# A change to a kernel

A Trainium2 kernel in raw Bass. Each change is traced through the code before it is run; then its result is given, and at the end why.

## The inputs

From the reference program:

~~~python
kernel_name = 'mk_recurrent_d2_jaxref_r8_5f2796'
~~~

The reference program's inputs, by name, type and shape:

~~~text
L0_attn_x: float32 [8, 512, 128]
L0_attn_down_w: float32 [128, 64]
L0_attn_down_b: float32 [64]
L0_attn_up_w: float32 [64, 128]
L0_attn_up_b: float32 [128]
L0_attn_norm1_w: float32 [64]
L0_attn_norm2_w: float32 [128]
L0_attn_qkv1_w: float32 [32, 96]
L0_attn_qkv1_b: float32 [96]
L0_attn_proj1_w: float32 [32, 32]
L0_attn_proj1_b: float32 [32]
L0_attn_rpb1: float32 [19, 8]
L0_attn_qkv2_w: float32 [32, 96]
L0_attn_qkv2_b: float32 [96]
L0_attn_proj2_w: float32 [32, 32]
L0_attn_proj2_b: float32 [32]
L0_attn_rpb2: float32 [39, 8]
L0_attn_ffn_w1: float32 [128, 256]
L0_attn_ffn_b1: float32 [256]
L0_attn_ffn_w2: float32 [256, 128]
L0_attn_ffn_b2: float32 [128]
L0_ffn_gate_w: float32 [8, 128]
L0_ffn_gate_b: float32 [8]
L0_ffn_w1: float32 [8, 256, 128]
L0_ffn_b1: float32 [8, 256]
L0_ffn_w3: float32 [8, 256, 128]
L0_ffn_b3: float32 [8, 256]
L0_ffn_w2: float32 [8, 128, 128]
L0_ffn_b2: float32 [8, 128]
L0_ffn_sw1: float32 [256, 128]
L0_ffn_sb1: float32 [256]
L0_ffn_sw3: float32 [256, 128]
L0_ffn_sb3: float32 [256]
L0_ffn_sw2: float32 [128, 128]
L0_ffn_sb2: float32 [128]
L1_attn_wq: float32 [128, 128]
L1_attn_wk: float32 [128, 128]
L1_attn_wv: float32 [128, 128]
L1_attn_wo: float32 [128, 128]
L1_attn_pope_bias: float32 [16, 8]
L1_ffn_ln_weight: float32 [128]
L1_ffn_router_w: float32 [128, 8]
L1_ffn_w1: float32 [8, 128, 352]
L1_ffn_w3: float32 [8, 128, 352]
L1_ffn_w2: float32 [8, 352, 128]
~~~

## The kernel

This version passes the check below. Parts that the changes do not touch are left out, as marked.

~~~python
from contextlib import ExitStack
import numpy as np
import concourse.bass as bass
from concourse import mybir
F32 = mybir.dt.float32
F32R = mybir.dt.float32r
ALU = mybir.AluOpType
ACT = mybir.ActivationFunctionType
AX = mybir.AxisListType
B, T, D = 8, 512, 128
NT = T // 128
E = 8
WIN = (10, 20)
# ... lines 14 to 19 left out
CHUNK_AT = {2: (0, 3), 3: (3, 7), 4: (7, 10)}
S_AT = (0, NWIN[0] * WIN[0] ** 2)
S_W = S_AT[1] + NWIN[1] * WIN[1] ** 2
H1, HD1 = 16, 8
# ... lines 24 to 49 stand in the diff
        def sb(name, shape, dt=F32):
            return ctx.enter_context(nc.sbuf_tensor(name, shape, dt))
        sem = {n: ctx.enter_context(nc.semaphore(n)) for n in " ".join(COUNTED.values()).split()}
        numbers = sorted(s.num for s in sem.values())
        counted = range(numbers[0], numbers[-1] + 1)
        assert len(counted) == len(numbers)
# ... lines 56 to 65 left out
        stacked, max_stacked, arrived = sem["stacked"], sem["max_stacked"], sem["arrived"]
        stored = ctx.enter_context(nc.semaphore("stored"))
        IDENT = sb("IDENT", [128, 128])
        HEADSUM = sb("HEADSUM", [128, 128])
        REV = sb("REV", [128, E])
# ... lines 71 to 94 left out
        SB0D = sb("SB0D", [128, 128])
# ... lines 96 to 103 left out
        W1D = sb("W1D", [128, E, NCH, 128])
# ... lines 105 to 115 left out
        SC = sb("SC", [128, 4100])
# ... lines 117 to 119 left out
        H = sb("H", [128, NT, 128])
        HT = sb("HT", [128, T])
        G = sb("G", [128, 2, 512])
        S0 = sb("S0", [128, NT, 128])
        RT = sb("RT", [128, 8, NT, E])
        RS = sb("RS", [128, 6, NT])
        CW = sb("CW", [128, NT, E])
        UL = sb("UL", [128, 2, 2, 512])
        TH = sb("TH", [128, 2, 512])
        A4 = sb("A4", [128, 4, 512])
        ACC = sb("ACC", [128, NT, 128])
        XRH = sb("XRH", [128, T], F32R)
# ... lines 132 to 155 stand in the diff
            eng.wait_ge(released, i + 1)
        block = ctx.enter_context(nc.Block())
        @block.sync
        def _(sp):
            x_t = A["x"].rearrange("(b t p) d -> b p t d", b=B, t=NT)
            y_t = A["y"].rearrange("(b t p) d -> b p t d", b=B, t=NT)
            sp.sem_inc(stored, 16)
            sp.dma_start(XIN[:], x_t[0]).then_inc(x_loaded, 16)
            n = [0]
            def small(dst, src):
                sp.dma_start(dst, src).then_inc(small_loaded, 16)
                n[0] += 1
            small(IDENT[:], A["ident"])
# ... lines 169 to 177 left out
            for r in range(2):
                small(WQKV[32 * r:32 * r + 32, r, :], A[f"qkv{r + 1}_w"])
                small(PROJB[32 * r:32 * r + 32, :], A[f"proj{r + 1}_b"])
                for g in range(4):
                    rows = slice(32 * g, 32 * g + 32)
                    small(QKVB[rows, r, :], A[f"qkv{r + 1}_b"])
# ... lines 184 to 210 left out
            def one_pass(i, last):
# ... lines 212 to 214 left out
                for comp in range(4):
                    if comp == 0:
                        sp.wait_ge(sem["hi"], 1)
                        sp.wait_ge(sem["lo"], 1)
                    dst = (QS, KS)[comp // 2]
                    for r, low in enumerate(((0, 0, 1), (0, 1, 0))[comp // 2]):
                        src = EF if low else EH
                        for par in range(2):
                            row = 64 * par + 16 * r + 8 * (comp % 2)
                            sp.dma_start(dst[row:row + 8, :, :].bitcast(F32),
                                         src[64 * par:64 * par + 64, comp, :]).then_inc(stacked, 16)
                sp.wait_ge(sem["m2"], 2)
# ... lines 227 to 232 left out
                sp.dma_start(y_t[i], S0[:]).then_inc(stored, 16)
# ... lines 234 to 239 left out
            sp.wait_ge(stored, 16 * (B + 1))
        @block.tensor
        def _(pe):
            def signal(ins, name):
                ins.then_inc(sem[name], 1)
            def transposes(i, src, rows, bank):
                for t in range(NT):
                    ins = pe.transpose(PS[0:rows, bank, 128 * t:128 * t + 128], src[:, t, :], IDENT[:])
                signal(ins, "tp")
            def tok_matmul(bank, width, lhs, rhs, name):
# ... lines 250 to 252 left out
                signal(ins, name)
# ... lines 254 to 258 left out
            def layer0(i):
                pe.wait_ge(sem["xn"], 1)
                transposes(i, XN, 128, 4)
                pe.wait_ge(sem["evac"], 1)
                tok_matmul(5, 64, XNT, DOWN[:], "down")
                tok_matmul(7, E, XNT, GATEW[:], "logits")
                for k in range(E + 3):
                    if k <= E:
                        for pair, ready, used in ((0, "gpair", "gused"), (1, "lpair", "lused")):
# ... lines 268 to 271 left out
                                                start=True, stop=True)
                            signal(ins, ready)
                    if k >= 2:
# ... lines 275 to 281 stand in the diff
                        for t in range(NT):
                            out = PS[:, 6, 128 * t:128 * t + 128]
                            if shared:
                                pe.matmul(out, CWT[:, 128 * t:128 * t + 128], B0D[:], start=True, stop=False)
                            ins = pe.matmul(out, AA[:, e % 2, 128 * t:128 * t + 128], W0D[:, e, :],
                                            start=not shared, stop=True)
                        signal(ins, "y")
                    attention0(i, k)
                pe.wait_ge(sem["gelu"], 2)
# ... lines 291 to 294 left out
                signal(ins, "ffn2")
            def attention0(i, k):
# ... lines 297 to 299 left out
                if k == 1:
                    pe.wait_ge(sem["evac"], 2)
# ... lines 302 to 309 left out
                    pe.wait_ge(sem["cw"], 1)
# ... lines 311 to 313 left out
                if k in CHUNK_AT:
                    for c in range(*CHUNK_AT[k]):
# ... lines 316 to 320 left out
                        else:
                            pe.wait_ge(sem["qkv_sb"], 2)
# ... lines 323 to 335 left out
                if k == 8:
                    pe.wait_ge(sem["ppT"], 1)
                    tok_matmul(5, 128, PPT, UPW[:], "up")
                if k == 9:
                    pe.wait_ge(sem["h"], 1)
                    transposes(i, H, 128, 4)
                if k == 10:
                    pe.wait_ge(sem["evac"], 3)
                    for c in range(2):
                        signal(pe.matmul(PS[:, 5 - c, :], FW1[:, 128 * c:128 * c + 128], HT[:],
                                         start=True, stop=True), "ffn1")
            def scores_for_max(i, h, half):
                n = 2 * h + half
                if n >= 2:
                    pe.wait_ge(sem["mx"], n - 1)
                rows = slice(64 * (h % 2), 64 * (h % 2) + SROWS)
                for s in range(2):
                    t = 2 * half + s
                    ins = pe.matmul(PS[:, 2 * half + s, :], QS[rows, h // 2, 128 * t:128 * t + 128],
                                    KS[rows, h // 2, :], start=True, stop=True)
                signal(ins, "mpair")
            def ff_pair(i, c):
                e, (f, m) = c // NCH, FCH[c % NCH]
                if c:
                    pe.wait_ge(sem["fused"], c)
                for s in range(2):
                    for n, (w, x) in enumerate(((W1H, XRH), (W1H, XRL), (W1L, XRH))):
                        ins = pe.matmul(PS[0:m, 4 + s, :], w[:, e, s, f:f + m], x[:], start=n == 0, stop=n == 2)
                signal(ins, "fpair")
# ... lines 365 to 371 stand in the diff
                                        A4[0:m, (NCH * e + c) % 4, 128 * t:128 * t + 128], W1D[0:m, e, c, :],
                                        start=c == 0 and t == 0, stop=c == NCH - 1 and t == NT - 1,
                                        skip_group_check=True)
                signal(ins, "y1")
            def layer1(i):
# ... lines 377 to 379 left out
                transposes(i, H, 128, 1)
                pe.wait_ge(sem["evac"], 4)
                for n in range(2):
                    signal(pe.matmul(PS[:, 2 + n, :], WATT[:, n, :], XNT[:], start=True, stop=True), "qk")
                tok_matmul(4, 128, XNT, WATT[:, 2, :], "v")
                pe.wait_ge(sem["evac"], 5)
# ... lines 386 to 435 stand in the diff
            with pe.Fori(0, B) as i:
                layer0(i)
                layer1(i)
                end_pass(pe, i)
        @block.scalar
        def _(act):
            def go(name, *a, **k):
                act.activation(*a, **k).then_inc(sem[name], 1)
            for n in range(2):
                act.wait_ge(stage_loaded, 32 * (n + 1))
                act.activation(W1H[:, 4 * n:4 * n + 4], STAGE, ACT.Copy).then_inc(setup_act, 1)
# ... lines 447 to 451 left out
            def layer0(i):
                act.wait_ge(sem["tp"], 1)
                go("evac", XNT[:], PS[:, 4, :], ACT.Copy)
                for k in range(E + 3):
                    if k <= E:
                        for s, (ready, used, done) in enumerate((("gpair", "gused", "h3g"), ("lpair", "lused", "h3l"))):
                            act.wait_ge(sem[ready], k + 1)
                            if k:
                                act.wait_ge(sem[used], k)
                            go(done, H3[:, s, :], PS[:, 2 * s + 1, :], ACT.Identity, bias=B0[:, k, 2 * s + 1:2 * s + 2])
# ... lines 462 to 469 stand in the diff
                    act.activation(XIT[:, 0:T], PS[0:64, 4, :], ACT.Copy, scale=N1W[:, 0:1])
                    go("evac", XIT[:, PADT:PADT + SHIFT[1]], PS[0:64, 4, 0:SHIFT[1]], ACT.Copy, scale=N1W[:, 0:1])
                    act.wait_ge(sem["lsub"], 1)
                    go("lexp", RT[:, 1], RT[:, 0], ACT.Exp)
                if k == 1:
                    for r in range(2):
                        act.wait_ge(sem["qkv"], r + 1)
                        for c in range(3):
                            ins = act.activation(QKV[r][:, c, :], PS[:, 5 - r, c * GRP[r]:(c + 1) * GRP[r]],
# ... lines 479 to 485 stand in the diff
                    s = SC[:, S_AT[r]:S_AT[r] + GRP[r] * WIN[r]]
                    go("wexp", s, s, ACT.Exp)
                if k == 7:
                    act.wait_ge(sem["proj"], 1)
                    go("ppT", PPT, PS[0:64, 4, :], ACT.Identity, bias=PROJB[:, 0:1])
# ... lines 491 to 493 left out
                if k == 9:
                    act.wait_ge(sem["tp"], 3)
                    go("evac", HT[:], PS[:, 4, :], ACT.Copy, scale=N2W[:, 0:1])
                if k == 10:
                    for c in range(2):
                        act.wait_ge(sem["ffn1"], c + 1)
                        go("gelu", G[:, c, :], PS[:, 5 - c, :], ACT.Gelu, bias=FB1[:, c:c + 1])
            def square_sums():
                for t in range(NT):
                    ins = act.activation(H[:, t, :], X1[:, t, :], ACT.Square, accum_out=SQ[:, t:t + 1])
                ins.then_inc(sem["sqs"], 1)
            def layer1(i):
                act.wait_ge(sem["acc"], E + 1)
                go("silu", TH[:, 0, :], ACC[:].rearrange("p t f -> p (t f)"), ACT.Tanh, scale=0.5)
                act.wait_ge(sem["xn"], 2)
                square_sums()
                act.wait_ge(sem["tp"], 4)
                go("evac", XNT[:], PS[:, 0, :], ACT.Copy)
                act.wait_ge(sem["tp"], 5)
                go("evac", HT[:], PS[:, 1, :], ACT.Copy, scale=LNW[:, 0:1])
                for n in range(2):
                    act.wait_ge(sem["qk"], n + 1)
                    go("qabs", AA[:, n, :], PS[:, 2 + n, :], ACT.Abs)
                for n in range(2):
                    act.wait_ge(sem["qabs"], n + 1)
                    go("qexp", AA[:, n, :], AA[:, n, :], ACT.Exp, scale=-1.0)
                for n in range(2):
# ... lines 521 to 541 stand in the diff
                act.wait_ge(sem["acc1"], E)
                go("silu", TH[:, 0, :], ACC[:].rearrange("p t f -> p (t f)"), ACT.Tanh, scale=0.5)
            with act.Fori(0, B) as i:
# ... lines 545 to 548 left out
        def _(pool):
            n = [0]
            def init(ins):
                n[0] += 1
                ins.then_inc(setup_pool, 1)
                pool.wait_ge(setup_pool, n[0])
            pool.memset(WQKV[:], 0.0).then_inc(zeroed, 1)
            pool.wait_ge(zeroed, 1)
            pool.memset(PROJ[:], 0.0).then_inc(zeroed, 1)
            pool.wait_ge(zeroed, 2)
            init(pool.memset(NHALF[:], -0.5))
# ... lines 560 to 566 stand in the diff
                w, s = WIN[r], SHIFT[r]
                init(pool.memset(MASK[r][96:128, 0:w - s, w - s:w], -100.0))
                init(pool.memset(MASK[r][96:128, w - s:w, 0:w - s], -100.0))
            pool.wait_ge(small_loaded, 16 * SMALL)
            for r in range(2):
                w = WIN[r]
                for q in range(w):
                    init(pool.tensor_copy(BIAS[r][:, q, :], RPB[r][:, w - 1 - q:2 * w - 1 - q]))
            assert n[0] == SETUP_P, n[0]
            pool.wait_ge(setup, SETUP_V)
            done = {}
            def go(name, ins):
                done[name] = done.get(name, 0) + 1
                ins.then_inc(sem[name], 1)
                pool.wait_ge(sem[name], done[name])
            def rsqrt(i, k, src, scale, eps):
                go("pstep", pool.tensor_scalar(VAR[:], src, scale, eps, ALU.mult, ALU.add))
                go("rstd", pool.tensor_tensor(RSTD[:], VAR[:], NHALF[:], ALU.pow))
            def layer0(i):
                pool.wait_ge(sem["stats"], 1)
                rsqrt(i, 1, MV[:, :, 1], 1.0, 1e-5)
                pool.wait_ge(sem["xn"], 1)
                go("xb", pool.tensor_tensor(X1[:], XN[:], bc(UPB[:], [128, NT, 128], 1), ALU.add))
                pool.wait_ge(sem["xi_sq"], 1)
# ... lines 591 to 602 stand in the diff
                        if k == k_sub:
                            pool.wait_ge(sem["wmax"], r + 1)
                            go("wsub", pool.tensor_tensor(s, s, bc(WM[r][:], [128, GRP[r], w], 2), ALU.subtract))
                        if k == k_pv:
# ... lines 607 to 609 left out
                            go("wpv", pool.tensor_tensor(s, s, bc(v, [128, NWIN[r], w, w], 2), ALU.mult))
                    if k == 8:
                        pool.wait_ge(sem["sqs"], 1)
                        rsqrt(i, 3, SQ[:], 1.0 / 128, 1e-6)
                    if k == 9:
                        pool.wait_ge(sem["h"], 1)
                        go("xb", pool.tensor_tensor(X1[:], X1[:], bc(FB2[:], [128, NT, 128], 1), ALU.add))
            def layer1(i):
                pool.wait_ge(sem["stats"], 2)
                rsqrt(i, 4, MV[:, :, 1], 1.0, 1e-5)
                pool.wait_ge(sem["sqs"], 2)
                rsqrt(i, 5, SQ[:], 1.0 / 128, 1e-5)
# ... lines 622 to 627 stand in the diff
                pool.wait_ge(sem["out"], 1)
                pool.wait_ge(arrived, 4)
                pool.sem_clear(counted)
                pool.sem_inc(released, 1)
        @block.vector
        def _(dve):
            count = [0]
            def go(name, ins):
                ins.then_inc(sem[name], 1)
            def step(i, ins):
                count[0] += 1
                ins.then_inc(sem["step"], 1)
                dve.wait_ge(sem["step"], count[0])
            n = [0]
            def init(ins):
                n[0] += 1
                ins.then_inc(setup, 1)
                dve.wait_ge(setup, n[0])
            for half in range(2):
                dve.wait_ge(setup_act, half + 1)
                hi = W1H[:, 4 * half:4 * half + 4]
                init(dve.tensor_tensor(W1L[:, 4 * half:4 * half + 4], STAGE, hi.bitcast(F32), ALU.subtract))
                if half == 0:
                    init(dve.memset(PB[:, 5:6], 0.0))
            dve.wait_ge(small_loaded, 16 * SMALL)
            pi = float(np.pi)
            init(dve.tensor_scalar(PB[:, 0:1], POPEB[:], 0.0, -2.0 * pi, ALU.min, ALU.max))
            init(dve.tensor_scalar(PB[:, 1:2], PB[:, 0:1], pi, 0.5, ALU.add, ALU.mult))
            init(dve.scalar_tensor_tensor(PB[:, 2:3], PB[:, 1:2], -1.0, PB[:, 1:2], ALU.mult, ALU.min))
            init(dve.tensor_scalar(PB[:, 2:3], PB[:, 2:3], pi / 2, None, ALU.add))
            assert n[0] == SETUP_H
            dve.wait_ge(setup_act, SETUP_A)
            init(dve.scalar_tensor_tensor(PB[:, 0:1], PB[:, 3:4], 2.0, PB[:, 4:5], ALU.mult, ALU.mult))
            init(dve.scalar_tensor_tensor(PB[:, 1:2], PB[:, 3:4], 2.0, PB[:, 3:4], ALU.mult, ALU.mult))
            init(dve.tensor_scalar(PB[:, 1:2], PB[:, 1:2], 1.0, None, ALU.subtract))
            init(dve.tensor_scalar(PB[:, 2:3], PB[:, 0:1], -1.0, None, ALU.mult))
            for m, (first, second) in enumerate(((0, 0), (1, 2))):
                init(dve.tensor_scalar(TRIG[:, 2 + m, :], TRIG[:, m, :], PB[:, 1:2], None, ALU.mult))
                init(dve.scalar_tensor_tensor(TRIG[:, 2 + m, :], TRIG[:, 1 - m, :], PB[:, second:second + 1],
                                              TRIG[:, 2 + m, :], ALU.mult, ALU.add))
            init(dve.tensor_scalar(QKVB[:, :, 0:1], QKVB[:, :, 0:1], 0.5, None, ALU.mult))
            assert n[0] == SETUP_V, n[0]
            dve.wait_ge(setup_pool, SETUP_P)
            dve.wait_ge(moe_loaded, 16 * 5)
            def layernorm(i, k, src, dst):
                for t in range(NT):
                    ins = dve.bn_stats(STAT[:, t, :], src[:, t, :])
                step(i, ins)
# ... lines 676 to 678 left out
                dve.wait_ge(sem["stats"], k)
                dve.wait_ge(sem["rstd"], 3 * k - 2)
                for t in range(NT):
# ... lines 682 to 693 stand in the diff
                step(i, dve.tensor_tensor(RT[:, 1], RT[:, 1], bc(RS[:, 2], s4, 2), ALU.mult))
                key = 1
                if biased:
                    key = 2
                    step(i, dve.tensor_tensor(RT[:, 2], RT[:, 1], bc(GATEB[:], s4, 1), ALU.add))
                for pick in range(2):
                    hot = RT[:, 3 + pick]
                    step(i, dve.tensor_reduce(RS[:, 3], RT[:, key], AX.X, ALU.max))
                    step(i, dve.tensor_tensor(hot, RT[:, key], bc(RS[:, 3], s4, 2), ALU.is_equal))
                    step(i, dve.tensor_tensor(hot, hot, bc(REV[:], s4, 1), ALU.mult))
                    step(i, dve.tensor_reduce(RS[:, 3], hot, AX.X, ALU.max))
                    step(i, dve.tensor_tensor(hot, hot, bc(RS[:, 3], s4, 2), ALU.is_equal))
                    if pick == 0:
# ... lines 707 to 713 stand in the diff
                layernorm(i, 1, XIN, XN)
                for k in range(E + 3):
                    if k <= E:
                        for s, (pair, h3, used) in enumerate((("gpair", "h3g", "gused"), ("lpair", "h3l", "lused"))):
                            dve.wait_ge(sem[pair], k + 1)
                            dve.wait_ge(sem[h3], k + 1)
                            if k >= 2:
# ... lines 721 to 749 stand in the diff
                step(i, dve.scalar_tensor_tensor(ACC[:], ACC[:], 0.5, S0[:], ALU.mult, ALU.mult))
                go("layer0", dve.tensor_tensor(XA[:], ACC[:], XIN[:], ALU.add))
                dve.wait_ge(sem["layer0"], 1)
            def attention0(i, k):
                if k == 0:
                    dve.wait_ge(sem["down"], 1)
                    step(i, dve.tensor_tensor(XI[:], ntok(PS[:, 5, 0:256]), bc(DOWNB[:], [128, NT, 64], 1), ALU.add))
                    step(i, dve.tensor_tensor(H[:, :, 0:64], XI[:], XI[:], ALU.mult))
# ... lines 758 to 764 stand in the diff
                        dve.wait_ge(sem["qkv_sb"], 2)
                    for c in range(first, last + 2):
                        if c < last:
# ... lines 768 to 770 left out
                            if c >= 2:
                                dve.wait_ge(sem["S"], c - 1)
                            dst = G[:, c % 2, 0:m * WIN[r] ** 2].rearrange("p (w q k) -> p w q k", w=m, q=WIN[r])
                            go("prod", dve.tensor_tensor(dst, bc(q, full, 3), bc(kk, full, 2), ALU.mult))
                        if c - 2 >= first:
                            r, w, m = CHUNKS[c - 2]
                            a = WIN[r] ** 2
                            dve.wait_ge(sem["S"], c - 1)
                            dst = SC[:, S_AT[r] + w * a:S_AT[r] + (w + m) * a].rearrange("p (w a) -> p w a", w=m)
                            src = PS[:, 4 + c % 2, 0:m * a].rearrange("p (w a) -> p w a", w=m)
                            bias = BIAS[r][:].rearrange("p q k -> p (q k)")
                            go("S_sb", dve.tensor_tensor(dst, src, bc(bias, [128, m, a], 1), ALU.add))
                            dve.wait_ge(sem["S_sb"], c - 1)
                if k in (2, 4):
                    r = k // 2 - 1
                    w, lastw = WIN[r], (PADT // WIN[r] - 1) % NWIN[r]
                    s = SC[96:128, S_AT[r] + lastw * w * w:S_AT[r] + (lastw + 1) * w * w]
                    step(i, dve.tensor_tensor(s, s, MASK[r][96:128].rearrange("p q k -> p (q k)"), ALU.add))
                    s = SC[:, S_AT[r]:S_AT[r] + GRP[r] * w].rearrange("p (n k) -> p n k", k=w)
                    go("wmax", dve.tensor_reduce(WM[r][:], s, AX.X, ALU.max))
                if k in (4, 6):
                    r = k // 2 - 2
                    s = SC[:, S_AT[r]:S_AT[r] + GRP[r] * WIN[r]].rearrange("p (n k) -> p n k", k=WIN[r])
                    dve.wait_ge(sem["wexp"], r + 1)
                    go("wsum", dve.tensor_reduce(WM[r][:], s, AX.X, ALU.add))
                    dve.wait_ge(sem["wsum"], r + 1)
                    step(i, dve.reciprocal(WM[r][:], WM[r][:]))
                if k in (5, 7):
                    r = k // 2 - 2
                    s = SC[:, S_AT[r]:S_AT[r] + GRP[r] * WIN[r]].rearrange("p (n k) -> p n k", k=WIN[r])
                    dve.wait_ge(sem["wpv"], r + 1)
                    step(i, dve.tensor_reduce(WO[r][:], s, AX.X, ALU.add))
                    go("wout", dve.tensor_tensor(WO[r][:], WO[r][:], WM[r][:], ALU.mult))
                if k == 8:
                    dve.wait_ge(sem["up"], 1)
                    dve.wait_ge(sem["xb"], 1)
                    go("x1", dve.tensor_tensor(X1[:], ntok(PS[:, 5, :]), X1[:], ALU.add))
                    dve.wait_ge(sem["x1"], 1)
                    dve.wait_ge(sem["rstd"], 3)
                    go("h", dve.tensor_tensor(H[:], X1[:], bc(RSTD[:], [128, NT, 128], 2), ALU.mult))
            def chunk(i, c):
                m = FCH[c % NCH][1]
# ... lines 813 to 833 stand in the diff
            def layer1(i):
                layernorm(i, 2, XA, X1)
# ... lines 836 to 841 stand in the diff
                for n in range(2):
                    dve.wait_ge(sem["mag"], n + 1)
                    go("emb_cos", dve.tensor_tensor(EF[:, 2 * n, :], TH[:, n, :], TRIG[:, 2 * n, :], ALU.mult))
                dve.wait_ge(sem["emb_cos"], 2)
                dve.wait_ge(sem["emb_sin"], 2)
# ... lines 847 to 882 stand in the diff
                step(i, dve.scalar_tensor_tensor(ACC[:], ACC[:], 0.5, ntok(PS[:, 1, :]), ALU.mult, ALU.mult))
                go("out", dve.tensor_tensor(S0[:], ACC[:], XA[:], ALU.add))
            with dve.Fori(0, B) as i:
# ... lines 886 to 892 stand in the diff
    g = {n: np.asarray(v) for n, v in inputs.items()}
    dense = np.ascontiguousarray
    w1 = np.concatenate([g["L0_ffn_w1"], g["L0_ffn_sw1"][None]])
# ... lines 896 to 901 left out
    order = np.array([(2 * j + par) * HD1 + d for par in range(2) for d in range(HD1) for j in range(8)])
    watt = np.stack([g["L1_attn_wq"].T[:, order], g["L1_attn_wk"].T[:, order],
                     g["L1_attn_wv"].T, g["L1_attn_wo"].T], 1)
    inv = np.float32(10000.0) ** (-(np.arange(HD1, dtype=np.float32) / np.float32(HD1)))
    freq = np.arange(T, dtype=np.float32)[None, :] * inv.astype(np.float32)[:, None]
    freq = freq[order % HD1].astype(np.float64)
    trig = np.stack([np.cos(freq), np.sin(freq)], 1).astype(np.float32)
    arrays = {
# ... lines 910 to 912 left out
        "rev": np.tile(np.arange(E, 0, -1, dtype=np.float32), (128, 1)),
# ... lines 914 to 927 left out
    ins, aps = {}, {}
# ... lines 929 to 935 left out
~~~

## The check

Each version is built for the chip and then run in the instruction-level simulator with its race detector on. The run must end, and the outputs must be finite and agree with the reference within bounds. A version can fail by a data race, a semaphore race, a deadlock, NaN or inf, wrong values, a read of memory that it has not written, or a refusal by the build. The simulator fills memory that was never written with NaN and refuses most reads of bytes that still belong to an earlier tile. The race detector takes semaphore waits and drains, with what follows from them, as order. Queue order serves between TensorE's matmuls and transposes, except in the row-tile case below; on another engine it does not order a compute instruction's write after an earlier compute instruction's read, whatever the distance. It also counts as data races, when nothing orders them, two engines on one PSUM bank and 32-partition quadrant, reads included; two matmuls from different row tiles of one tiling mode into one bank and quadrant; and two Pool instructions in which different Q7 cores both read or both write the same 16 partitions, the cores being counted from each operand's start partition. A wait on an engine's compute instruction covers its earlier compute instructions. Most reads of SBUF or PSUM bytes last written under another tensor's name are refused, padding included.

## Change 1, to the kernel above

~~~diff
--- before.py
+++ after.py
@@ -24,26 +24,39 @@
 FF = 352
 FCH = [(0, 128), (128, 128), (256, 96)]
 NCH = len(FCH)
-STEPS = 83
+V_W = H1 * (HD1 + 1) + 32 - (HD1 + 1)
 SMALL = 51
 SETUP_H, SETUP_V, SETUP_P, SETUP_A = 7, 16, 41, 4
+LEAD = 6
 SROWS = 48
 LIMIT, ALPHA = 7.0, 1.702
 COUNTED = {
     "TensorE":
-        "tp down logits gpair lpair y qkv cwt S proj up ffn1 ffn2 qk v fpair mpair y1 mt st pv wo",
+        "tp down logits gpair lpair y qkv cwt S proj up ffn1 ffn2 qk v fpair mpair y1 oq mt st pv wo",
     "ScalarE":
-        "evac lexp h3g h3l th qkv_sb cwT wexp ppT sqs gelu qabs qexp qln v_sb fth ex silu",
+        "evac lexp h3g h3l th ys ys1 qkv_sb cwT wexp ppT sqs gelu qabs qexp qln v_sb fth ex silu",
     "GpSimd":
         "rstd gg lc wsub wpv xb emb_sin pstep",
     "VectorE":
         "stats xn xi_sq xi lsub cw gused lused a acc prod S_sb wmax wsum wout x1 h s0 layer0 xrh mag "
-        "emb_cos hi lo mx m2 fused acc1 ot out step",
+        "emb_cos hi lo mx m2 fused acc1 oe ot out step",
     "DMA":
         "stacked max_stacked",
     "all":
         "arrived",
 }
+def plan1():
+    pairs, out, c = 2 * H1, [], 0
+    for n in range(pairs + 1):
+        upto = LEAD + (E * NCH - LEAD) * n // pairs
+        while c < upto:
+            out.append(("chunk", c))
+            if c % NCH == 0 and c:
+                out.append(("down", c // NCH - 1))
+            c += 1
+        if n < pairs:
+            out.append(("max", n))
+    return out
 def build(nc, A):
     ctx = ExitStack()
     with ctx:
@@ -132,24 +145,23 @@
         XRL = sb("XRL", [128, T], F32R)
         QS = sb("QS", [128, 8, T], F32R)
         KS = sb("KS", [128, 8, T], F32R)
-        V = sb("V", [128, NT, H1, HD1 + 1])
+        V = sb("V", [128, NT, V_W])
         MX = sb("MX", [128, NT, H1])
-        DEN = sb("DEN", [128, 2, 32])
+        DEN = sb("DEN", [128, 4, 16])
         PS = ctx.enter_context(nc.psum_tensor("PS", [128, 8, 512], F32))
         AA, H3 = A4[:, 0:2, :], A4[:, 2:4, :]
         PPT = HT[0:64, :]
         CWT = XN[0:E].rearrange("p t f -> p (t f)")
         XA = XN
+        YS = S0
         EH = SC[:, 0:4 * T].rearrange("p (c n) -> p c n", c=4)
         M2 = G[0:H1]
         EF = UL[:].rearrange("p a b n -> p (a b) n")
-        P = SC[:, 0:4096].rearrange("p (s k n) -> p s k n", s=2, k=NT)
+        P = SC[:, 0:4096].rearrange("p (s a n) -> p s a n", s=2, a=4)
         STAGE = SC[:, 0:4 * 2 * FF].rearrange("p (e b f) -> p e b f", e=4, b=2)
         ntok = lambda ap: ap.rearrange("p (t f) -> p t f", t=NT)
         def bc(ap, shape, axis):
             return ap.unsqueeze(axis).to_broadcast(shape)
-        def obank(h):
-            return PS[:, 7 if h < 8 else 6, 0:288].rearrange("p (h t d) -> p h t d", h=8, t=NT)
         def end_pass(eng, i):
             eng.wait_ge(sem["out"], 1)
             eng.sem_inc(arrived, 1)
@@ -275,7 +287,7 @@
                         e = k - 2
                         pe.wait_ge(sem["a"], e + 1)
                         if e:
-                            pe.wait_ge(sem["acc"], e)
+                            pe.wait_ge(sem["ys"], e)
                         shared = e == E
                         if shared:
                             pe.wait_ge(sem["cwT"], 1)
@@ -365,7 +377,7 @@
             def ff_down(i, e):
                 pe.wait_ge(sem["fused"], NCH * (e + 1))
                 if e:
-                    pe.wait_ge(sem["acc1"], e)
+                    pe.wait_ge(sem["ys1"], e)
                 for c, (f, m) in enumerate(FCH):
                     for t in range(NT):
                         ins = pe.matmul(PS[:, 6, 128 * t:128 * t + 128],
@@ -386,50 +398,57 @@
                 tok_matmul(7, E, HT, ROUTW[:], "logits")
                 pe.wait_ge(sem["v_sb"], 1)
                 pe.wait_ge(sem["xrh"], 2)
-                ff_pair(i, 0)
-                pe.wait_ge(stacked, 16 * 24)
-                for hp in range(8):
-                    scores_for_max(i, 2 * hp, 0)
-                    if hp:
-                        ff_pair(i, 3 * hp)
-                    scores_for_max(i, 2 * hp, 1)
-                    ff_pair(i, 3 * hp + 1)
-                    if hp:
-                        ff_down(i, hp - 1)
-                    scores_for_max(i, 2 * hp + 1, 0)
-                    ff_pair(i, 3 * hp + 2)
-                    scores_for_max(i, 2 * hp + 1, 1)
+                for what, n in plan1():
+                    if what == "chunk":
+                        ff_pair(i, n)
+                    elif what == "down":
+                        ff_down(i, n)
+                    else:
+                        if n == 0:
+                            pe.wait_ge(stacked, 16 * 24)
+                        scores_for_max(i, n // 2, n % 2)
                 pe.wait_ge(sem["mx"], 32)
                 for t in range(NT):
                     ins = pe.transpose(PS[0:H1, 7, 128 * t:128 * t + 128], MX[:, t, :], IDENT[:])
                 signal(ins, "mt")
                 ff_down(i, E - 1)
                 pe.wait_ge(max_stacked, 16 * 4)
-                for h in range(H1 + 1):
-                    if h < H1:
-                        rows = slice(64 * (h % 2), 64 * (h % 2) + SROWS + 2)
+                for n in range(4 * NT + 2):
+                    if n < 4 * NT:
+                        k = n % NT
                         for half in range(2):
-                            if h:
-                                pe.wait_ge(sem["ex"], 2 * h - 1 + half)
-                            for s in range(2):
-                                k = 2 * half + s
-                                ins = pe.matmul(PS[:, 2 * half + s, :], KS[rows, h // 2, 128 * k:128 * k + 128],
+                            if n:
+                                pe.wait_ge(sem["ex"], 2 * n - 1 + half)
+                            for a in range(2 * half, 2 * half + 2):
+                                h = n // NT * 4 + a
+                                rows = slice(64 * (h % 2), 64 * (h % 2) + SROWS + 2)
+                                ins = pe.matmul(PS[:, a, :], KS[rows, h // 2, 128 * k:128 * k + 128],
                                                 QS[rows, h // 2, :], start=True, stop=True)
                             signal(ins, "st")
-                    if h:
-                        g = h - 1
-                        pe.wait_ge(sem["ex"], 2 * g + 2)
-                        if g == 0:
+                    if 1 <= n <= 4 * NT:
+                        g, k = divmod(n - 1, NT)
+                        pe.wait_ge(sem["ex"], 2 * n)
+                        if n == 1:
                             pe.wait_ge(sem["m2"], 2)
-                        if g == 8:
-                            pe.wait_ge(sem["acc1"], E)
-                        out = obank(g)
-                        for q in range(NT):
-                            for k in range(NT):
-                                ins = pe.matmul(out[:, g % 8, q, :], P[:, g % 2, k, 128 * q:128 * q + 128],
-                                                V[:, k, g, :], start=k == 0, stop=k == NT - 1)
+                        if n == 5:
+                            pe.wait_ge(sem["ys1"], E)
+                        if g >= 2 and k == 0:
+                            pe.wait_ge(sem["oe"], g - 1)
+                        for a in range(4):
+                            at = (4 * g + a) * (HD1 + 1)
+                            ins = pe.matmul(PS[32 * a:32 * a + 32, 7 - g % 2, :], V[:, k, at:at + 32],
+                                            P[:, (n - 1) % 2, a, :], start=k == 0, stop=k == NT - 1)
                         signal(ins, "pv")
-                pe.wait_ge(sem["ot"], 2)
+                    if n >= 2 and (n - 2) % NT == NT - 1:
+                        g = (n - 2) // NT
+                        pe.wait_ge(sem["oe"], g + 1)
+                        if g >= 2:
+                            pe.wait_ge(sem["ot"], g - 1)
+                        for t in range(NT):
+                            ins = pe.transpose(PS[:, 4 + g % 2, 128 * t:128 * t + 128],
+                                               A4[:, g % 2, 128 * t:128 * t + 128], IDENT[:])
+                        signal(ins, "oq")
+                pe.wait_ge(sem["ot"], 4)
                 transposes(i, H, 128, 0)
                 pe.wait_ge(sem["evac"], 6)
                 tok_matmul(1, 128, HT, WATT[:, 3, :], "wo")
@@ -462,8 +481,21 @@
                         act.wait_ge(sem["gg"], k + 1)
                         if k >= 2:
                             act.wait_ge(sem["a"], k - 1)
-                        go("th", TH[:, k % 2, :], UL[:, k % 2, 0, :], ACT.Tanh, scale=0.5 * ALPHA)
+                        go("th", TH[:, k % 2, :], UL[:, k % 2, 0, :], ACT.Silu, scale=ALPHA)
+                    if k >= 2:
+                        e = k - 2
+                        act.wait_ge(sem["y"], e + 1)
+                        if e == 0:
+                            act.wait_ge(stored, 16 * (i + 1))
+                        if e:
+                            act.wait_ge(sem["acc"], e)
+                        weighted(e, "ys", CW[:, :, e:e + 1] if e < E else None)
                     attention0(i, k)
+            def weighted(e, name, gate):
+                for t in range(NT):
+                    ins = act.activation(YS[:, t, :], PS[:, 6, 128 * t:128 * t + 128], ACT.Copy,
+                                         scale=1.0 / ALPHA if gate is None else gate[:, t, :])
+                ins.then_inc(sem[name], 1)
             def attention0(i, k):
                 if k == 0:
                     act.wait_ge(sem["tp"], 2)
@@ -479,7 +511,7 @@
                                                  ACT.Identity, bias=QKVB[:, r, c:c + 1], scale=0.5 if c == 0 else 1.0)
                         ins.then_inc(sem["qkv_sb"], 1)
                     act.wait_ge(sem["cwt"], 1)
-                    go("cwT", CWT, PS[0:E, 7, :], ACT.Copy, scale=4.0)
+                    go("cwT", CWT, PS[0:E, 7, :], ACT.Copy, scale=ALPHA ** 2)
                 if k in (3, 5):
                     r = k // 2 - 1
                     act.wait_ge(sem["wsub"], r + 1)
@@ -521,21 +553,30 @@
                     act.wait_ge(sem["qexp"], n + 1)
                     go("qln", AA[:, n, :], AA[:, n, :], ACT.Ln, bias=1.0)
                 act.wait_ge(sem["v"], 1)
-                go("v_sb", V[:, :, :, 0:HD1], PS[:, 4, :].rearrange("p (t h d) -> p t h d", t=NT, h=H1), ACT.Copy)
+                go("v_sb", V[:, :, 0:H1 * (HD1 + 1)].rearrange("p t (h d) -> p t h d", h=H1)[:, :, :, 0:HD1], PS[:, 4, :].rearrange("p (t h d) -> p t h d", t=NT, h=H1), ACT.Copy)
                 act.wait_ge(sem["lsub"], 2)
                 go("lexp", RT[:, 1], RT[:, 0], ACT.Exp)
-                for c in range(E * NCH):
-                    f, m = FCH[c % NCH]
-                    act.wait_ge(sem["fpair"], c + 1)
-                    if c >= 2:
-                        act.wait_ge(sem["fused"], c - 1)
-                    go("fth", TH[0:m, c % 2, :], PS[0:m, 4, :], ACT.Tanh, scale=0.5)
-                for h in range(H1):
+                for what, n in plan1() + [("down", E - 1)]:
+                    if what == "chunk":
+                        m = FCH[n % NCH][1]
+                        act.wait_ge(sem["fpair"], n + 1)
+                        if n == 0:
+                            act.wait_ge(sem["emb_cos"], 2)
+                            act.wait_ge(sem["emb_sin"], 2)
+                        if n >= 2:
+                            act.wait_ge(sem["fused"], n - 1)
+                        go("fth", TH[0:m, n % 2, :], PS[0:m, 4, :], ACT.Silu)
+                    elif what == "down":
+                        act.wait_ge(sem["y1"], n + 1)
+                        if n:
+                            act.wait_ge(sem["acc1"], n)
+                        weighted(n, "ys1", CW[:, :, n:n + 1])
+                for n in range(4 * NT):
                     for half in range(2):
-                        act.wait_ge(sem["st"], 2 * h + half + 1)
-                        if h >= 2:
-                            act.wait_ge(sem["pv"], h - 1)
-                        go("ex", P[:, h % 2, 2 * half:2 * half + 2, :], PS[:, 2 * half:2 * half + 2, :], ACT.Exp,
+                        act.wait_ge(sem["st"], 2 * n + half + 1)
+                        if n >= 2:
+                            act.wait_ge(sem["pv"], n - 1)
+                        go("ex", P[:, n % 2, 2 * half:2 * half + 2, :], PS[:, 2 * half:2 * half + 2, :], ACT.Exp,
                            scale=HD1 ** -0.5)
                 act.wait_ge(sem["tp"], 6)
                 go("evac", HT[:], PS[:, 0, :], ACT.Copy)
@@ -560,7 +601,7 @@
             for r in range(2):
                 init(pool.memset(MASK[r][96:128], 0.0))
             init(pool.memset(XIT[:, T:XIT_W], 0.0))
-            init(pool.memset(V[:, :, :, HD1:HD1 + 1], 1.0))
+            init(pool.memset(V[:], 1.0))
             for row in (32, 96):
                 init(pool.memset(KS[row:row + SROWS - 32 + 2].bitcast(F32), 1.0))
             for r in range(2):
@@ -591,12 +632,16 @@
                 rsqrt(i, 2, SQ[:], 1.0 / 64, 1e-6)
                 for k in range(E + 3):
                     if k <= E:
-                        u = UL[:, k % 2, 0, :]
                         v = UL[:, k % 2, 1, :]
-                        pool.wait_ge(sem["gused"], k + 1)
-                        go("gg", pool.tensor_scalar(u, u, LIMIT, None, ALU.min))
                         pool.wait_ge(sem["lused"], k + 1)
                         go("lc", pool.tensor_scalar(v, v, LIMIT, -LIMIT, ALU.min, ALU.max))
+                    if k >= 2:
+                        e = k - 2
+                        pool.wait_ge(sem["ys"], e + 1)
+                        if e:
+                            go("acc", pool.tensor_tensor(ACC[:], YS[:], ACC[:], ALU.add))
+                        else:
+                            go("acc", pool.tensor_tensor(ACC[:], YS[:], bc(SB0D[:], [128, NT, 128], 1), ALU.add))
                     for r, (k_sub, k_pv) in enumerate(((2, 4), (4, 6))):
                         w = WIN[r]
                         s = SC[:, S_AT[r]:S_AT[r] + GRP[r] * w].rearrange("p (n k) -> p n k", k=w)
@@ -622,6 +667,12 @@
                 for n in range(2):
                     pool.wait_ge(sem["mag"], n + 1)
                     go("emb_sin", pool.tensor_tensor(EF[:, 2 * n + 1, :], TH[:, n, :], TRIG[:, 2 * n + 1, :], ALU.mult))
+                for e in range(E):
+                    pool.wait_ge(sem["ys1"], e + 1)
+                    if e:
+                        go("acc1", pool.tensor_tensor(ACC[:], YS[:], ACC[:], ALU.add))
+                    else:
+                        go("acc1", pool.tensor_copy(ACC[:], YS[:]))
             with pool.Fori(0, B) as i:
                 layer0(i)
                 layer1(i)
@@ -682,12 +733,13 @@
                     ins = dve.tensor_scalar(dst[:, t, :], src[:, t, :], MV[:, t, 0:1], RSTD[:, t:t + 1],
                                             ALU.subtract, ALU.mult)
                 go("xn", ins)
-            def routing(i, k, biased):
-                s4 = [128, NT, E]
+            def routing_logits(i, k):
                 logits = ntok(PS[:, 7, 0:NT * E])
                 dve.wait_ge(sem["logits"], k)
                 step(i, dve.tensor_reduce(RS[:, 0], logits, AX.X, ALU.max))
-                go("lsub", dve.tensor_tensor(RT[:, 0], logits, bc(RS[:, 0], s4, 2), ALU.subtract))
+                go("lsub", dve.tensor_tensor(RT[:, 0], logits, bc(RS[:, 0], [128, NT, E], 2), ALU.subtract))
+            def routing(i, k, biased, scale):
+                s4 = [128, NT, E]
                 dve.wait_ge(sem["lexp"], k)
                 step(i, dve.tensor_reduce(RS[:, 1], RT[:, 1], AX.X, ALU.add))
                 step(i, dve.reciprocal(RS[:, 2], RS[:, 1]))
@@ -707,7 +759,7 @@
                         step(i, dve.scalar_tensor_tensor(RT[:, 5], hot, -1e30, RT[:, key], ALU.mult, ALU.add))
                         key = 5
                 step(i, dve.tensor_tensor(RT[:, 6], RT[:, 3], RT[:, 4], ALU.add))
-                go("cw", dve.scalar_tensor_tensor(CW[:], RT[:, 6], 0.5, RT[:, 1], ALU.mult, ALU.mult))
+                go("cw", dve.scalar_tensor_tensor(CW[:], RT[:, 6], scale, RT[:, 1], ALU.mult, ALU.mult))
                 dve.wait_ge(sem["cw"], k)
             def layer0(i):
                 dve.wait_ge(x_loaded, 16 * (i + 1))
@@ -721,29 +773,21 @@
                                 dve.wait_ge(sem["a"], k - 1)
                             go(used, dve.scalar_tensor_tensor(UL[:, k % 2, s, :], PS[:, 2 * s, :],
                                                               B0[:, k, 2 * s:2 * s + 1], H3[:, s, :], ALU.add, ALU.mult))
+                        dve.wait_ge(sem["gused"], k + 1)
+                        u = UL[:, k % 2, 0, :]
+                        go("gg", dve.tensor_scalar(u, u, LIMIT, None, ALU.min))
                     if 1 <= k <= E + 1:
                         e = k - 1
                         th = TH[:, e % 2, :]
                         dve.wait_ge(sem["th"], e + 1)
-                        step(i, dve.scalar_tensor_tensor(th, th, 1.0, UL[:, e % 2, 0, :], ALU.add, ALU.mult))
                         dve.wait_ge(sem["lc"], e + 1)
                         if e >= 2:
                             dve.wait_ge(sem["y"], e - 1)
                         go("a", dve.scalar_tensor_tensor(AA[:, e % 2, :], UL[:, e % 2, 1, :], 1.0, th, ALU.add, ALU.mult))
-                    if k >= 2:
-                        e = k - 2
-                        dve.wait_ge(sem["y"], e + 1)
-                        if e:
-                            dve.wait_ge(sem["acc"], e)
-                        for t in range(NT):
-                            gate = CW[:, t, e:e + 1] if e < E else 0.5
-                            ins = dve.scalar_tensor_tensor(ACC[:, t, :], PS[:, 6, 128 * t:128 * t + 128], gate,
-                                                           ACC[:, t, :] if e else SB0D[:], ALU.mult, ALU.add)
-                        go("acc", ins)
                     attention0(i, k)
                 dve.wait_ge(sem["ffn2"], 1)
                 dve.wait_ge(sem["xb"], 2)
-                dve.wait_ge(stored, 16 * (i + 1))
+                dve.wait_ge(sem["acc"], E + 1)
                 step(i, dve.tensor_tensor(S0[:], ntok(PS[:, 4, :]), X1[:], ALU.add))
                 dve.wait_ge(sem["silu"], 1)
                 step(i, dve.scalar_tensor_tensor(ACC[:], ntok(TH[:, 0, :]), 1.0, ACC[:], ALU.add, ALU.mult))
@@ -758,7 +802,8 @@
                     go("xi_sq", dve.tensor_reduce(SQ[:], H[:, :, 0:64], AX.X, ALU.add))
                     dve.wait_ge(sem["rstd"], 2)
                     go("xi", dve.tensor_tensor(XI[:], XI[:], bc(RSTD[:], [128, NT, 64], 2), ALU.mult))
-                    routing(i, 1, True)
+                    routing_logits(i, 1)
+                    routing(i, 1, True, 1.0 / ALPHA)
                 if k in CHUNK_AT:
                     first, last = CHUNK_AT[k]
                     if k == 2:
@@ -813,21 +858,9 @@
                 th = TH[0:m, c % 2, :]
                 dve.wait_ge(sem["fpair"], c + 1)
                 dve.wait_ge(sem["fth"], c + 1)
-                step(i, dve.scalar_tensor_tensor(th, th, 1.0, PS[0:m, 4, :], ALU.add, ALU.mult))
                 if c >= 4:
                     dve.wait_ge(sem["y1"], (c - 4) // NCH + 1)
                 go("fused", dve.tensor_tensor(A4[0:m, c % 4, :], PS[0:m, 5, :], th, ALU.mult))
-            def accumulate(i, e):
-                dve.wait_ge(sem["y1"], e + 1)
-                if e:
-                    dve.wait_ge(sem["acc1"], e)
-                for t in range(NT):
-                    y, gate = PS[:, 6, 128 * t:128 * t + 128], CW[:, t, e:e + 1]
-                    if e:
-                        ins = dve.scalar_tensor_tensor(ACC[:, t, :], y, gate, ACC[:, t, :], ALU.mult, ALU.add)
-                    else:
-                        ins = dve.tensor_scalar(ACC[:, t, :], y, gate, None, ALU.mult)
-                go("acc1", ins)
             def row_max(i, h, half):
                 dve.wait_ge(sem["mpair"], 2 * h + half + 1)
                 go("mx", dve.tensor_reduce(MX[:, 2 * half:2 * half + 2, 8 * (h % 2) + h // 2], PS[:, 2 * half:2 * half + 2, :], AX.X, ALU.max))
@@ -836,6 +869,11 @@
                 dve.wait_ge(sem["xn"], 2)
                 dve.wait_ge(sem["rstd"], 5)
                 go("h", dve.tensor_tensor(H[:], X1[:], bc(RSTD[:], [128, NT, 128], 2), ALU.mult))
+                dve.wait_ge(sem["evac"], 5)
+                go("xrh", dve.tensor_copy(XRH[:], HT[:]))
+                dve.wait_ge(sem["xrh"], 1)
+                go("xrh", dve.tensor_tensor(XRL[:], HT[:], XRH[:].bitcast(F32), ALU.subtract))
+                routing_logits(i, 2)
                 for n in range(2):
                     dve.wait_ge(sem["qln"], n + 1)
                     go("mag", dve.scalar_tensor_tensor(TH[:, n, :], PS[:, 2 + n, :], 0.0, AA[:, n, :], ALU.max, ALU.add))
@@ -847,36 +885,30 @@
                 go("hi", dve.tensor_copy(EH.bitcast(F32R), EF))
                 dve.wait_ge(sem["hi"], 1)
                 go("lo", dve.tensor_tensor(EF, EF, EH, ALU.subtract))
-                dve.wait_ge(sem["evac"], 5)
-                go("xrh", dve.tensor_copy(XRH[:], HT[:]))
-                dve.wait_ge(sem["xrh"], 1)
-                go("xrh", dve.tensor_tensor(XRL[:], HT[:], XRH[:].bitcast(F32), ALU.subtract))
-                routing(i, 2, False)
-                chunk(i, 0)
-                for hp in range(8):
-                    row_max(i, 2 * hp, 0)
-                    if hp:
-                        chunk(i, 3 * hp)
-                    row_max(i, 2 * hp, 1)
-                    chunk(i, 3 * hp + 1)
-                    if hp:
-                        accumulate(i, hp - 1)
-                    row_max(i, 2 * hp + 1, 0)
-                    chunk(i, 3 * hp + 2)
-                    row_max(i, 2 * hp + 1, 1)
+                routing(i, 2, False, 1.0)
+                for what, n in plan1():
+                    if what == "chunk":
+                        chunk(i, n)
+                    elif what == "max":
+                        row_max(i, n // 2, n % 2)
                 dve.wait_ge(sem["mt"], 1)
                 go("m2", dve.tensor_scalar(M2[:, 0, :].bitcast(F32R), PS[0:H1, 7, :], -1.0, None, ALU.mult))
                 dve.wait_ge(sem["m2"], 1)
                 go("m2", dve.scalar_tensor_tensor(M2[:, 1, :].bitcast(F32R), PS[0:H1, 7, :], -1.0, M2[:, 0, :],
                                                   ALU.mult, ALU.subtract))
-                accumulate(i, E - 1)
-                for g in range(2):
-                    dve.wait_ge(sem["pv"], 8 * g + 8)
-                    o = obank(8 * g)
-                    den = DEN[:, g, :].rearrange("p (h t) -> p h t", h=8)
+                for g in range(4):
+                    dve.wait_ge(sem["pv"], NT * (g + 1))
+                    if g == 0:
+                        dve.wait_ge(sem["y1"], E)
+                    if g >= 2:
+                        dve.wait_ge(sem["oq"], g - 1)
+                    go("oe", dve.tensor_copy(A4[:, g % 2, :], PS[:, 7 - g % 2, :]))
+                    dve.wait_ge(sem["oq"], g + 1)
+                    o = PS[:, 4 + g % 2, :].rearrange("p (t a r) -> p t a r", t=NT, a=4)
+                    den = DEN[:, g, :].rearrange("p (t a) -> p t a", t=NT)
                     step(i, dve.reciprocal(den, o[:, :, :, HD1]))
-                    dst = H[:].rearrange("p t (h d) -> p h t d", h=H1)[:, 8 * g:8 * g + 8]
-                    go("ot", dve.tensor_tensor(dst, o[:, :, :, 0:HD1], bc(den, [128, 8, NT, HD1], 3), ALU.mult))
+                    dst = H[:].rearrange("p t (h d) -> p t h d", h=H1)[:, :, 4 * g:4 * g + 4]
+                    go("ot", dve.tensor_tensor(dst, o[:, :, :, 0:HD1], bc(den, [128, NT, 4, HD1], 3), ALU.mult))
                 dve.wait_ge(sem["silu"], 2)
                 step(i, dve.scalar_tensor_tensor(ACC[:], ntok(TH[:, 0, :]), 1.0, ACC[:], ALU.add, ALU.mult))
                 dve.wait_ge(sem["wo"], 1)
@@ -886,7 +918,6 @@
                 layer0(i)
                 layer1(i)
                 end_pass(dve, i)
-            assert count[0] == STEPS, count[0]
 def kernel(**inputs):
     import concourse.bacc as bacc
     from concourse.bass_utils import run_bass_kernel_spmd
~~~

### Trace

1. Hunks in order.
- Constants: `V_W` = 16·9+32−9 = 167, `LEAD` = 6, new semaphores `ys ys1 oq oe`, new `plan1`, `STEPS` dropped.
- Buffers: `V` [128,4,167], `DEN` [128,4,16], `YS = S0`, `P` indexed slot/head/query, `obank` gone.
- PE: `y` waits `ys`; `ff_down` waits `ys1`; layer 1 follows `plan1`; attention runs four heads per key block, with PV into 32-partition quadrants of banks 7/6 and transposes `oq` into banks 4/5.
- ACT: Silu for `th` and `fth`, `weighted` evacuates bank 6 to `YS`, `cwT` scale ALPHA², exp order by n.
- Pool: whole-`V` memset; `gg` leaves; `acc` and `acc1` arrive.
- DVE: `gg` arrives, accumulation leaves, routing is split, `xrh` moves earlier, output path `oe`/`ot` is new.

2. Layer 0 algebra. Silu(ALPHA·u) = ALPHA·u·sigmoid(ALPHA·u), so `a` carries a factor ALPHA. `CW` now has 1/ALPHA, which cancels it. The bias path gives `CWT` = w/ALPHA·ALPHA² = w·ALPHA, and the shared gate 1/ALPHA returns w. Layer 1 uses plain Silu with scale 1.0, where earlier 2·silu met 0.5. The values agree.

3. Do `ys` and `acc` protect bank 6 and `YS`? PE y(e) waits `ys` ≥ e. ACT weighted(e) waits `y` ≥ e+1 and `acc` ≥ e, so Pool has read the earlier `YS`. Pool waits `ys` ≥ e+1 and its own `go` waits each sum, so `ACC` chains. At e=0 ACT waits `stored` 16(i+1), covering the previous output DMA. At e=8 `acc` becomes 9, and both ACT silu and DVE's `S0` write wait `acc` ≥ E+1.

4. Can layer 0 stall? At k=2, DVE issues gused, lused, gg(3), then a(1) on th 2 and lc 2. ACT does th 3, then needs y 1, which PE issues after a 1. Pool does lc 3, then waits ys 1. At k=8, Pool acc(6) precedes its `sqs` wait, while ACT's weighted(6) precedes square_sums; y(6) needs a 7 and ys 6, both from earlier. At k=9, `h` comes from DVE k=8. At k=10, of the `y` outputs only y(8) remains. No cycle.

5. `gg` on DVE: `dve.wait_ge(sem["gused"], k + 1)` stands before the in-place min. The rewrite of `UL[:, k%2]` two trips later waits `a` ≥ k−1, and a(k−2) had waited on th and lc, so the ACT and Pool users are covered. TH rewrite waits `a` ≥ k−1 on ACT. Gate reads of `CW` follow cw → DVE's wait → a → y → ACT.

6. Layer 1 head. DVE now waits `evac` 5 before `mag`. ACT reaches evac 5 from tp 5 before its qk work; PE needs only `h`, already issued. `logits` 2 follows evac 5 and v, and ACT's v_sb needs no DVE. Hence `lsub` 2 comes early and `qln` is still free to arrive. Might an early `fth` overwrite `TH` while embeddings read it? The n == 0 waits on `emb_cos` 2 and `emb_sin` 2 answer that question.

7. `plan1` by hand. At n=0 upto=6: chunks 0..3, down 0, chunks 4, 5, then max 0. At n=16 upto=15. At n=31 upto=23, and n=32 adds chunk 23. Downs come at c=3,6,...,21, giving 0..6, and down 7 is separate. DVE chunk 4 waits y1 1, which PE signals before chunk 4. Chunk 7 waits y1 2, signalled after chunk 6 and needing fused 6 and ys1 1. ACT follows the same order and waits fused n−1. `A4` slot reuse: c=7 replaces c=3 of expert 1, covered by y1 2. Max pair n waits mx n−1, the previous user of that bank half. It advances.

8. `YS` in layer 1: ys1(0) follows y1 1, hence DVE's fused, after the layer-0 `S0` read was waited. Pool's first `tensor_copy` into `ACC` is also after that. Final `S0` write follows silu 2, which follows `acc1` 8, after Pool's last read of `YS`.

9. Attention counts. At n, PE half 0 waits ex 2n−1 and half 1 waits ex 2n, matching ACT increments 2n+1 and 2n+2 per index. ACT at n waits pv n−1, freeing slot n%2 used by n−2. PE signals pv n at its trip n. Last exp total 32 is waited at n=16. Bank a always receives row group 64·(a%2), because h = 4g+a; the switch from max scores is separated by mx 32. So no two row tiles share a bank unordered.

10. PV shapes. `V[:, k, at:at+32]` peaks at 135+32 = 167, the exact width. `init(pool.memset(V[:], 1.0))` writes the tail; column 8 of every head stays one, since ACT writes only 0:HD1. The memset now overlaps v_sb bytes, but DVE's setup_pool wait leads to everything in the pass, including `v`. The output is 32 partitions at 32a by 512, one bank. Do four interleaved groups in one bank clear each other? The Trainium skill's PSUM page says first_mm clears bank × written quadrants, so each a owns its bits.

11. Output banks. Bank 7 starts after m2 2 (n=1), bank 6 after ys1 8 (n=5). For g=2 PE waits oe 1, for g=3 oe 2. All 128 partitions are written before `oe`. `A4[:, g%2]` is freed by y1 8 at g=0 and oq g−1 from g=2. Transposes occur at n=5,9,13,17, within range 18, waiting oe g+1 and ot g−1 from g=2. Banks 4/5 were released by fused 24. After transposing, column 32a+r holds head 4g+a, and `o[..., HD1]` is its sum. `den` is [128,4,4], and dst [128,4,4,8] matches. DVE's wait oq 1 needs PE n=5, where pv 5 needs exp and ys1 8, which ACT issues before its exps: no cycle.

12. Other rules. Pool touches only SBUF. ACT copy with a [128,1] scale is legal. The SBUF page lets fp32 operands start at such 4-byte multiples. `V` grows 368 bytes; the total cannot be formed. New semaphores are waited to their last value before `out`: ys 9 and ys1 8 by Pool, oe 4 by PE, oq 4 by DVE, so the clear is ordered. `gg` listed under GpSimd only names a semaphore in the printed use. Lines 56 to 65 are left out.

13. Weighing: no fault was found. The riskiest access is ACT's rewrite of `YS`, aliased to `S0`, closed by `act.wait_ge(sem["acc"], e)` and the `stored` wait. Remaining risk lies in unseen lines and Silu support. The forecast is a pass.

Verdict before the run: it passes the check (chance of passing: 84 in 100).

### Result

The version passed the check.

## Why change 1 passed

A near version failed with a data race:

~~~text
RaceCondition: Single-core race (core 0)
WRITE(TH) without proper synchronization with prior op READ(TH) which is Pool instruction #83, but this WRITE is only synchronized with Pool instructions through #82.
Prior Instruction I-1685 :  PL TensorTensor wait:S[mag]>=1 out=[dt.float32@UL_set+512:[[2048, 128], [1, 512]]] in=[dt.float32@TH_set:[[1024, 128], [1, 512]], dt.float32@TRIG_set+512:[[2048, 128], [1, 512]]] op=AluOpType.mult  update:S[emb_sin]++1
Current Instruction I-1275 : ACT Activation wait:S[fpair]>=1 out=[dt.float32@TH_set:[[1024, 128], [1, 512]]] in=[dt.float32@PS_set+2048:[[4096, 128], [1, 512]], 0, 1, 0] func=ActivationFunctionType.Silu  update:S[fth]++1
~~~

From that version to this one:

~~~diff
--- before.py
+++ after.py
@@ -561,4 +561,7 @@
                         m = FCH[n % NCH][1]
                         act.wait_ge(sem["fpair"], n + 1)
+                        if n == 0:
+                            act.wait_ge(sem["emb_cos"], 2)
+                            act.wait_ge(sem["emb_sin"], 2)
                         if n >= 2:
                             act.wait_ge(sem["fused"], n - 1)
~~~

The place that breaks most easily is the first reuse of `TH` in layer 1. The embeddings read it: on DVE for `emb_cos` and on Pool for `emb_sin`. ACT then overwrites it with `go("fth", TH[0:m, n % 2, :], PS[0:m, 4, :], ACT.Silu)`.

PE issued chunk 0 ahead of `pe.wait_ge(stacked, 16 * 24)` before the change too; with `LEAD = 6` it now issues six chunks there. In both versions the first `ff_pair` needs just `v_sb` and `xrh` 2; what the change moves is `xrh`, which now comes before `mag` on DVE. So `fpair` 1 can arrive while Pool still reads `TH`.

The near version lacks the two n == 0 waits. Its message names exactly this pair: Pool's TensorTensor with `wait:S[mag]>=1`, reading `TH_set`, against ACT's Silu with `wait:S[fpair]>=1`. Here `act.wait_ge(sem["emb_sin"], 2)` orders Pool's reads and `act.wait_ge(sem["emb_cos"], 2)` orders DVE's, for both halves.

Before the change, `xrh` followed DVE's waits on `emb_cos` 2 and `emb_sin` 2, so `v_sb` and `xrh` before `ff_pair(i, 0)` already carried that order. The deciding rule, from the check's description and the message, is that a write must be ordered after another engine's earlier read by semaphore waits or drains, with what follows from them.

On a chip. No chip run of this version is shown, and a pass in the simulator leaves that open.

The trace in hindsight. The forecast was right. Step 6 asked the deciding question, about an early `fth` over `TH`, and closed it with the n == 0 waits; it did not say why the old order had vanished. Step 13 ranked `YS` as riskiest, while the near version's failure was in `TH`.

Step 7's numbers hold when recounted: for chunk 4, `if c >= 4:` waits `y1` (4 − 4)//3 + 1 = 1, and for chunk 7 it waits (7 − 4)//3 + 1 = 2, signalled after chunk 6. 

The pass settles, for the checker, step 13's doubts about unseen lines and Silu support.

To carry over. When a change moves work earlier past a block of waits, list every buffer that work overwrites and find, for each engine that still reads it, a wait that orders the write after those reads.
